# A change to a kernel

A Trainium2 kernel in raw Bass. Each change is traced through the code before it is run; then its result is given, and at the end why.

## The inputs

From the reference program:

~~~python
kernel_name = 'mk_recurrent_d2_jaxref_r8_1ba477'
~~~

The reference program's inputs, by name, type and shape:

~~~text
L0_attn_x: float32 [1, 2048, 256]
L0_attn_W_qkv: float32 [768, 256]
L0_attn_W_out: float32 [256, 256]
L0_ffn_weight: float32 [256, 256]
L0_ffn_bias: float32 [256]
L1_attn_qkv_w: float32 [768, 256]
L1_attn_qkv_b: float32 [768]
L1_attn_out_w: float32 [256, 256]
L1_attn_out_b: float32 [256]
L1_attn_alibi_slopes: float32 [16]
L1_ffn_gate_w: float32 [8, 256]
L1_ffn_gate_b: float32 [8]
L1_ffn_w1: float32 [8, 512, 256]
L1_ffn_b1: float32 [8, 512]
L1_ffn_w2: float32 [8, 256, 256]
L1_ffn_b2: float32 [8, 256]
~~~

## The kernel

This version passes the check below. Parts that the changes do not touch are left out, as marked.

~~~python
from contextlib import ExitStack
import concourse.bass as bass
from concourse import mybir
F32, F16, BF16, I32 = mybir.dt.float32, mybir.dt.float16, mybir.dt.bfloat16, mybir.dt.int32
ALU = mybir.AluOpType
ACT = mybir.ActivationFunctionType
AX = mybir.AxisListType
P = 128
S, D = 2048, 256
H, HD = 16, 16
KK = D // P
NT = S // P
CH = 512
NC = S // CH
TC = CH // P
E, I = 8, 256
WS = 16.0
LN_EPS = 1e-5
L0_EPS = 1e-9
POS = 12
LOADS = (((0, 1, 3), (1, 1, 2), (2, 1, 1)), ((0, 3, 1), (0, 2, 1), (0, 1, 1)))
ROWS_A = POS + 6 * HD
ROWS_B = ROWS_A + 3
ROWS8 = POS * H // 2
ORDER = (0, 1, 2, 3)
PAIRS = H // 2
# ... lines 27 to 31 left out
RING = 8
# ... lines 33 to 35 left out
SLOTS = 256
BLOCKS = (2 * S + E * (SLOTS - 1)) // SLOTS
# ... lines 38 to 53 left out
TURN_AT = {chunk_end(m) - 1 + 5: m for m in range(NC * PAIRS)}
HEADS_AT = {chunk_end(m) - 1 + LEAD + 11: m for m in range(NC * PAIRS)}
BLOCK_AT = {FIRST_BLOCK + EVERY * b: b for b in range(BLOCKS)}
DOWN_AT = {n + 22: b for n, b in BLOCK_AT.items()}
FETCH_AT = {n - 16: b for n, b in BLOCK_AT.items()}
# ... lines 59 to 70 stand in the diff
    return bass.ds(start, size)
def build(nc, x, w_qkv0, w_out0, w_ffn, b_ffn, w_qkv1, b_qk1, b_v1, w_out1, b_out1, slopes, pos_rows, pick,
          masks, ident, sel, table, gate_w, gate_b, w1, b1, w2, b2, out):
    ctx = ExitStack()
    with ctx:
        def sb(name, shape, dt=F32):
            return ctx.enter_context(nc.sbuf_tensor(name, shape, dt))
        def sem(name):
            return ctx.enter_context(nc.semaphore(name))
        XO = sb("XO", [P, NT, D])
        ACC = sb("ACC", [P, NT, D])
        XT = sb("XT", [P, 2, KK, S], F16)
# ... lines 83 to 86 left out
        OPS = sb("OPS", [P, 4, 2, S], BF16)
        PR = sb("PR", [P, RING + 1, CH])
        YT = sb("YT", [P, 2, KK, CH])
        U = sb("U", [P, 2, CH])
        VS = sb("VS", [P, 4, NT, HD + 1])
        WO1 = sb("WO1", [P, KK, D])
        POSR = sb("POSR", [ROWS8, 2, S], BF16)
# ... lines 94 to 97 left out
        SCL = sb("SCL", [ROWS8, 2, 2])
        MASK = sb("MASK", [P, 4, P], BF16)
        IDN = sb("IDN", [P, P])
        SEL = sb("SEL", [P, 2 * HD + 2])
# ... lines 102 to 111 left out
        NAUGHT = PR[:, RING, :].bitcast(F16)[:, 0:2 * D]
# ... lines 113 to 120 left out
        MT = sb("MT", [24, 2, P], BF16)
        RC = sb("RC", [P, 2, TC, 2])
# ... lines 123 to 129 stand in the diff
        EXPERT = sb("EXPERT", [P, 24], I32)
# ... lines 131 to 133 left out
        ops32 = OPS[:, :, :, :].rearrange("p a b s -> p (a b s)").bitcast(F32)
# ... lines 135 to 139 left out
        pr32 = PR[:, :, :].rearrange("p r n -> p (r n)")
# ... lines 141 to 147 left out
        WQG = 3 * D + E
# ... lines 149 to 153 left out
        FULL = u32[:, 768:960].rearrange("p (b e) -> p b e", b=24)
# ... lines 155 to 162 stand in the diff
        XN = ACC
        xt16 = XT[:, :, :, :].rearrange("p a k s -> p (a k s)")
# ... lines 165 to 170 stand in the diff
        XB = [WB[:, b, 1536:2048].bitcast(F16).rearrange("p (j k n) -> p j k n", j=2, k=KK) for b in range(2)]
# ... lines 172 to 175 left out
        FH = vv32[:, 1536:1792].bitcast(F16).rearrange("p (k n) -> p k n", k=KK)
        FL = vv32[:, 1792:2048].bitcast(F16).rearrange("p (k n) -> p k n", k=KK)
        WO0 = vv32[:, 2048:2560].rearrange("p (k n) -> p k n", k=KK)
        WF = vv32[:, 2560:3072].rearrange("p (k n) -> p k n", k=KK)
        QF = vv32[:, 3072:3584].rearrange("p (k n) -> p k n", k=KK)
# ... lines 181 to 186 left out
        QP = [part.bitcast(BF16).rearrange("p (m j n) -> p m j n", m=2, j=3)[:, m] for part in
              (w2flat[:, 2 * WQG:2 * WQG + 1536], TG[:, :, :, :].rearrange("p a b n -> p (a b n)")[:, 0:1536])
              for m in range(2)]
        RIVAL = u32[:, 512:768].rearrange("p (t e f) -> p t e f", t=TC, e=E)
        EQUAL = u32[:, 768:1024].rearrange("p (t e f) -> p t e f", t=TC, e=E)
        PROWS = [w2flat[0:ROWS8, 2 * WQG + 1024 * n:2 * WQG + 1024 * n + 1024].bitcast(BF16) for n in range(2)]
        parts = nc.dram_tensor("qk_parts", (2, 3, D, S), BF16, kind="Internal").ap()
        all_rows = nc.dram_tensor("position_rows", (2, ROWS8, 2, S), BF16, kind="Internal").ap()
        x_rows = nc.dram_tensor("x_rows", (SLOTS * BLOCKS, 2 * D), F16, kind="Internal").ap()
        y_rows = nc.dram_tensor("y_rows", (SLOTS * BLOCKS, D), F32, kind="Internal").ap()
        x1_dram = nc.dram_tensor("x1_rows", (P, NT, D), F32, kind="Internal").ap()
        PS = [ctx.enter_context(nc.psum_tensor(f"bank{i}", [P, CH], F32)) for i in range(8)]
        MTP = PS[7][0:6 * TC, 256:256 + P // 2].bitcast(BF16)
        w_in0, cast_in, w_ffn_in, w_out_in, w_q1_in = (
            sem("w_in0"), sem("cast_in"), sem("w_ffn_in"), sem("w_out_in"), sem("w_q1_in"))
        small_in, const_in, table_in, memset_done, w0h = (
            sem("small_in"), sem("const_in"), sem("table_in"), sem("memset_done"), sem("w0h"))
# ... lines 204 to 213 left out
        nd, nd2, numden, rcp, outT = (
            sem("nd"), sem("nd2"), sem("numden"), sem("rcp"), sem("outT"))
        z_ps, s_ps, z_read, gate_a, gate_mid = (
            sem("z_ps"), sem("s_ps"), sem("z_read"), sem("gate_a"), sem("gate_mid"))
        x1_add, x1_spill, qk_ps, qk_v, qk_p0 = (
# ... lines 219 to 228 stand in the diff
            sem("row_max"), sem("max_part"), sem("mt_ps"), sem("mt_copied"), sem("b_scored"))
        b_exped, pv_done, u_ready, o_ps, o_rc = (
            sem("b_exped"), sem("pv_done"), sem("u_ready"), sem("o_ps"), sem("o_rc"))
        o_normed, up_ps, glu_done, gate_th, gate_read = (
            sem("o_normed"), sem("up_ps"), sem("glu_done"), sem("gate_th"), sem("gate_read"))
        y_ready, ye_ps, ye_copied, carry, ot_ps = (
            sem("y_ready"), sem("ye_ps"), sem("ye_copied"), sem("carry"), sem("ot_ps"))
        count_ps, sorting, xr_high, xr_low = (
            sem("count_ps"), sem("sorting"), sem("xr_high"), sem("xr_low"))
        rows_made, ranked = sem("rows_made"), sem("ranked")
        rows_kept = [sem("rows_kept0"), sem("rows_kept1")]
        first_in = [sem(f"first_in{c}") for c in range(NC)]
        half_added = sem("half_added")
        rows_zero, x_scattered, y_added = sem("rows_zero"), sem("x_scattered"), sem("y_added")
        block_in = [sem("block_in0"), sem("block_in1")]
        y_stored = [sem("y_stored0"), sem("y_stored1")]
# ... lines 245 to 250 left out
        parts_out = [sem(f"parts_out{m}") for m in range(4)]
# ... lines 252 to 254 left out
        mrow = [sem(f"mrow{s}") for s in range(NC)]
        x_in = [sem(f"x_in{c}") for c in range(NC)]
        block = ctx.enter_context(nc.Block())
        def wait(eng, semaphore, count):
            if not (isinstance(count, int) and count <= 0):
                eng.wait_ge(semaphore, count)
# ... lines 261 to 271 left out
        def _(sp):
            def fetch_experts(q):
                for half in range(2):
                    e = 2 * q + half
                    sp.dma_start(raw_of(e), w1[:, 1024 * e:1024 * e + 1024]).then_inc(
                        (last_in if e >= E - 2 else raw_in)[half], 16)
# ... lines 278 to 280 left out
            fetch_experts(0)
# ... lines 282 to 298 stand in the diff
                    fetch_experts(E // 2 - 1)
                sp.wait_ge(x1_add, 2 * c + 2)
                sp.dma_start(x1_dram[:, TC * c:TC * c + TC, :], XO[:, TC * c:TC * c + TC, :]).then_inc(x1_spill, 16)
            def load(h):
                sp.dma_start(OPS[0:POS, h % 4, :, :], all_rows[h // 8, POS * (h % 8):POS * (h % 8) + POS, :, :]).then_inc(
                    opa_in[h // 2 % 2], 16)
                for side in range(2):
                    row = POS
                    for first, parts_of, times_of in LOADS[side]:
                        rows = HD * parts_of * times_of
                        src = parts[side, first:first + parts_of, HD * h:HD * h + HD, :]
                        if times_of > 1:
# ... lines 311 to 331 stand in the diff
                    sp.dma_start(OPS[0:POS, h, :, cols], all_rows[0, POS * h:POS * h + POS, :, cols]).then_inc(first_in[c], 16)
                    for side in range(2):
                        row = POS
                        for first, parts_of, times_of in LOADS[side]:
                            rows = HD * parts_of * times_of
                            src = parts[side, first:first + parts_of, HD * h:HD * h + HD, cols]
                            if times_of > 1:
# ... lines 339 to 344 stand in the diff
                             ONEB[0:3, :].unsqueeze(1).broadcast_to([3, NC, CH])).then_inc(ones_in, 16)
            for m in range(4):
                sp.wait_ge(parts_out[m], 16 * NC)
            load(2)
            load(3)
# ... lines 350 to 356 stand in the diff
                    sp.wait_ge(v_ps, NT)
                    sp.wait_ge(w1l_done, E)
                    sp.wait_ge(b1_prep, 3)
                e = sp.value_load(EXPERT[0:1, b:b + 1], min_val=0, max_val=E - 1)
# ... lines 361 to 366 stand in the diff
            def store_block(b):
                sp.wait_ge(ye_copied, b + 1)
# ... lines 369 to 376 stand in the diff
                    store_block(STORE_AT[n - 1])
# ... lines 378 to 391 left out
        def _(pool):
# ... lines 393 to 447 left out
            for c in range(NC - 1):
# ... lines 449 to 451 left out
                if c + 1 < E // 2 - 1:
                    scale(c + 1)
            back(NC - 1)
# ... lines 455 to 460 stand in the diff
                pool.wait_ge(row_max, m + 1)
                pool.tensor_tensor(NP[:, par, :, 0, :], NM[:, par, :, :], nought, ALU.add).then_inc(max_part, 1)
                pool.wait_ge(max_part, 5 * m + 1)
                pool.tensor_tensor(NR[:, par, 0, :, :], NM[:, par, :, :], NP[:, par, :, 0, :], ALU.subtract).then_inc(max_part, 1)
                pool.wait_ge(max_part, 5 * m + 2)
                pool.tensor_tensor(NP[:, par, :, 1, :], NR[:, par, 0, :, :], nought, ALU.add).then_inc(max_part, 1)
                pool.wait_ge(max_part, 5 * m + 3)
# ... lines 468 to 473 stand in the diff
            pool.wait_ge(v_copied, NT)
# ... lines 475 to 531 left out
        def _(act):
# ... lines 533 to 539 left out
            act.dma_start(BROW[0:1, D:2 * D], b_out1).then_inc(small_in, 16)
            act.dma_start(BROW[0:1, 3 * D:], gate_b).then_inc(small_in, 16)
            act.dma_start(GW[:, :, :], gate_w).then_inc(small_in, 16)
            act.dma_start(BQK[:, :], b_qk1).then_inc(small_in, 16)
            act.dma_start(WO1[:, :, :], w_out1).then_inc(small_in, 16)
# ... lines 545 to 551 stand in the diff
                for k in range(KK):
                    wait(act, xt_ps, k0 + KK * c + k + 1)
                    act.activation(XTH[:, k, ds(CH * c, CH)], PS[k][:, :], ACT.Copy).then_inc(xth, 1)
            def front(c):
                high(c, 0)
                for n, (m, t) in enumerate(((0, 0), (1, 1), (2, 4), (3, 5))):
# ... lines 558 to 566 left out
                    act.activation(RE[:, m, :], bank[:, :], ACT.Relu, scale=1 / WS).then_inc(relus, 1)
            def back(c):
                for r in range(2):
                    wait(act, z_ps, 2 * c + r + 1)
                    if c:
# ... lines 572 to 577 stand in the diff
                    act.activation(W1H[:, 1024 * e:1024 * e + 1024], raw_of(e), ACT.Copy).then_inc(w1h_done, 1)
            front(0)
# ... lines 580 to 600 stand in the diff
            act.wait_ge(phi_q, 2 * NC)
# ... lines 602 to 604 left out
            def values(c, tiles):
# ... lines 606 to 612 left out
            for c in range(NC):
                for m in range(4):
                    side = m // 2
                    wait(act, qk_ps, 4 * c + m + 1)
                    wait(act, qk_r1, 4 * c)
                    scale = 1 / WS if side else HD ** -0.5 / WS
# ... lines 619 to 638 left out
            def gate_tanh(b, f):
# ... lines 640 to 646 stand in the diff
                               bias=BB[:, b % 2, 2, f:f + 1]).then_inc(gate_th, 1)
            def gate_linear(b, f):
# ... lines 649 to 674 stand in the diff
                    act.wait_ge(mrow[(m - 2) % NC], 32 * ((m - 2) // NC + 1))
                act.activation(MT[:, m % 2, :], MTP, ACT.Copy).then_inc(mt_copied, 1)
# ... lines 677 to 699 left out
            for n in range(STEPS):
# ... lines 701 to 705 left out
                for f in range(2):
                    if n - 4 - 9 * f in BLOCK_AT:
# ... lines 708 to 724 stand in the diff
            for n in range(len(END_AT), NT // 2):
                end_out(n)
        @block.vector
        def _(dve):
# ... lines 729 to 785 left out
                    dve.tensor_tensor(FL[:, k, :], PS[6 + k][:, 0:D], FH[:, k, :], ALU.subtract).then_inc(ffn_split, 1)
# ... lines 787 to 793 stand in the diff
                if c:
# ... lines 795 to 797 left out
                if c >= 2:
# ... lines 799 to 804 stand in the diff
                    wait(dve, relus, 4 * c + m + 1)
                    wait(dve, nd2, 2 * c)
                    dve.scalar_tensor_tensor(PH[:, m, :], EX[:, m, :], 1.0, RE[:, m, :], ALU.min, ALU.add)\
# ... lines 808 to 838 left out
            def gated(c):
                for r in range(2):
                    wait(dve, gate_a, 2 * c + r + 1)
                    wait(dve, s_ps, 2 * c + r + 1)
                    dve.scalar_tensor_tensor(GT[:, r, :], PS[6 + r][:, :], 0.5 * HD ** -0.5, GT[:, r, :], ALU.mult, ALU.mult)\
                        .then_inc(gate_mid, 1)
            def next_stats(c):
# ... lines 846 to 852 stand in the diff
                dve.wait_ge(slope_part, 2)
                dve.tensor_copy(SLP[:, 1, :], SLR[:, :]).then_inc(slope_part, 1)
                dve.wait_ge(slope_part, 3)
                dve.tensor_tensor(SLR[:, :], SLR[:, :], SLP[:, 1, :], ALU.subtract).then_inc(slope_part, 1)
                dve.wait_ge(slope_part, 4)
                dve.tensor_copy(SLP[:, 2, :], SLR[:, :]).then_inc(slope_part, 1)
                dve.wait_ge(slope_part, 5)
                for side in range(2):
                    dve.tensor_scalar(SCL[:, side, :], SLP[:, 0, :], PICK[:, side, 0:1], PICK[:, side, 3:4],
                                      ALU.mult, ALU.add).then_inc(scl, 1)
                for j in (1, 2):
                    for side in range(2):
# ... lines 865 to 871 stand in the diff
                    front(c + 1, c + 2 < NC)
# ... lines 873 to 882 left out
            def scale_biases():
                dve.tensor_scalar(B1S[:, :, 0, :], B1[:, :, 0, :], WS, None, ALU.mult).then_inc(b1_prep, 1)
# ... lines 885 to 908 stand in the diff
                    wait(dve, qk_p0, 4 * c + m + 1)
                    wait(dve, qk_p2, 4 * c)
                    dve.tensor_tensor(QR[:, m, :], QV[:, m, :], QP[m][:, 0, :], ALU.subtract).then_inc(qk_r1, 1)
# ... lines 912 to 917 left out
                for m in range(4):
# ... lines 919 to 929 stand in the diff
                dve.wait_ge(gate_th, 2 * b + f + 1)
                dve.scalar_tensor_tensor(GT[:, b % 2, half], TH[:, b % 2, half], 1.0, GT[:, b % 2, half],
                                         ALU.add, ALU.mult).then_inc(glu_done, 1)
            def linear(b, f):
                half = slice(SLOTS * f, SLOTS * f + SLOTS)
# ... lines 935 to 952 stand in the diff
            STEP8, BLOCK24 = E * NT + 8, E * NT + 32
            found = FSLOT.rearrange("p a t -> p (a t)")[:, 0:24]
# ... lines 955 to 1016 stand in the diff
            def reduce_a(tile):
                p, c, j, xq, gg = place_a(tile)
                width = CH if gg < ORDER[c] else P * (xq + 1)
# ... lines 1020 to 1051 left out
            for n in range(STEPS):
                if n < TOTAL:
                    reduce_a(n)
                    ended = ends_of(n)
# ... lines 1056 to 1068 stand in the diff
                    m = HEADS_AT[n - 1]
# ... lines 1070 to 1083 left out
        def _(pe):
            mm = pe.matmul
# ... lines 1086 to 1117 left out
            def back(c):
# ... lines 1119 to 1130 left out
                for r in range(2):
                    wait(pe, z_read, 2 * c + r + 1)
                    wait(pe, outT, 2 * c + 2)
                    for q in range(2):
                        for k in range(KK):
                            last = mm(PS[6 + r][:, D * q:D * q + D], OT0[:, k, P * (2 * r + q):P * (2 * r + q) + P],
# ... lines 1137 to 1144 left out
            for k in range(KK):
                for o in range(KK):
                    last = pe.transpose(PS[6 + k][:, P * o:P * o + P], QF[:, o, P * k:P * k + P], IDN[:, :])
                last.then_inc(ffn_t, 1)
# ... lines 1149 to 1155 stand in the diff
                back(c)
# ... lines 1157 to 1159 left out
            for c in range(NC):
                pe.wait_ge(xth, KK * (NC + c) + KK)
                pe.wait_ge(xtl, KK * (NC + c) + KK)
                for m in range(4):
                    wait(pe, qk_v, 4 * c)
                    cols = slice(P * m, P * m + P)
# ... lines 1166 to 1169 left out
                cols = slice(2 * D, 3 * D + E)
                for t in range(TC):
# ... lines 1172 to 1175 left out
                    if tile >= 2:
                        pe.wait_ge(lg_copied, tile - 1)
                    mm(bank, ONE1[0:1, 1, :], BROW[0:1, 2 * D:], start=True, stop=False)
                    pairs(bank, [lambda k: WQH[:, k, cols], lambda k: WQL[:, k, cols]], x_tile(c, t), False,
                          first=False).then_inc(v_ps, 1)
# ... lines 1181 to 1187 stand in the diff
                last = mm(PS[5][:, SLOTS * part:SLOTS * part + SLOTS], W1B[b % 2][:, wp, col:col + P],
                          XB[b % 2][:, dp, k, :], start=j == 0, stop=j == 5)
                if j == 5:
                    last.then_inc(up_ps, 1)
            def down(b):
                pe.wait_ge(y_ready, 2 * b + 2)
                for q in range(2):
                    for f in range(KK):
                        last = mm(PS[7][:, D * q:D * q + D], YT[:, b % 2, f, P * q:P * q + P], W2B[b % 2][:, f, :],
                                  start=f == 0, stop=f == KK - 1)
                last.then_inc(ye_ps, 1)
            def count_tokens():
                pe.wait_ge(sorting, MARKED)
                pe.wait_ge(gate_mid, 2 * NC)
                pe.wait_ge(lg_copied, NT)
                marks = HOT[:, :, :].rearrange("p e t -> p (e t)")
                mm(PS[6][:, 0:P], MASK[:, 3, :], marks, start=True, stop=True)
# ... lines 1205 to 1227 stand in the diff
                width = CH if gg < a else P * (xq + 1)
# ... lines 1229 to 1239 left out
                last = mm(bank[:, 0:width], OPS[0:ROWS_A, h % 4, 0, P * (TC * a + xq):P * (TC * a + xq) + P],
                          OPS[0:ROWS_A, h % 4, 1, CH * gg:CH * gg + width], start=True, stop=gg < a)
                if gg == a:
                    last = mm(bank[:, P * xq:P * xq + P], MASK[:, 0, :], MASK[:, 2, :], start=False, stop=True)
# ... lines 1244 to 1291 left out
            def end_turn(n):
# ... lines 1293 to 1298 left out
                for k in range(KK):
                    for t in range(2):
                        last = pe.transpose(end_banks(n)[0][:, P * (2 * k + t):P * (2 * k + t) + P],
                                            XO[:, 2 * END_PAIRS[n] + t, P * k:P * k + P], IDN[:, :])
                last.then_inc(ot_ps, 1)
            def end_project(n):
                wait(pe, fin_b, n - 1)
                pe.wait_ge(ot_copied, n + 1)
                for t in range(2):
                    o = end_banks(n)[1][:, D * t:D * t + D]
                    mm(o, ONE1[0:1, 0, :], BROW[0:1, D:2 * D], start=True, stop=False)
                    for k in range(KK):
                        last = mm(o, TQ[:, n % 2, P * (2 * k + t):P * (2 * k + t) + P], WO1[:, k, :],
                                  start=False, stop=k == KK - 1)
                last.then_inc(fin_ps, 1)
            pe.wait_ge(cast_in, 32)
# ... lines 1315 to 1330 stand in the diff
                    if tile >= LAG and (tile - LAG) % QUADS == QUADS - 1:
# ... lines 1332 to 1387 left out
    return table, pos_rows.astype(np.float32), pick, masks.astype(np.float32), np.eye(P, dtype=np.float32), sel
# ... lines 1389 to 1397 left out
    x, wqkv0, wout0, wf, bf, wqkv1, bqkv1, wout1, bout1, slopes, gw, gb, w1, b1, w2, b2 = a
# ... lines 1399 to 1408 left out
    ins, feed = {}, {}
# ... lines 1410 to 1412 left out
        ins[name] = nc.dram_tensor("in_" + name, v.shape, mybir.dt.from_np(v.dtype), kind="ExternalInput").ap()
# ... lines 1414 to 1416 left out
~~~

## The check

Each version is built for the chip and then run in the instruction-level simulator with its race detector on. The run must end, and the outputs must be finite and agree with the reference within bounds. A version can fail by a data race, a semaphore race, a deadlock, NaN or inf, wrong values, a read of memory that it has not written, or a refusal by the build. The simulator fills memory that was never written with NaN and refuses most reads of bytes that still belong to an earlier tile.

## Change 1, to the kernel above

~~~diff
--- before.py
+++ after.py
@@ -59,12 +59,11 @@
 STORE_AT = {n + 1: b for n, b in DOWN_AT.items()}
 STEPS = TOTAL + LEAD
 END_PAIRS = [2 * c + r for c in ORDER for r in range(2)]
-MARKED, GAP, PLACED, EXPERTS_KNOWN, WEIGHED, SORTED = 1, 6, 19, 22, 28, 29
+MARKED, GAP, PLACED, EXPERTS_KNOWN, SORTED = 3, 8, 21, 24, 28
 END_AT = {650: 0, 655: 1, 661: 2, 665: 3, 675: 4, 679: 5}
 ADD_AT = {FIRST_BLOCK + EVERY * BLOCKS + 24 + 3 * n: t
           for n, t in enumerate([2 * q + r for q in END_PAIRS for r in range(2)])}
-GATHERS = 6
-BIAS_AT = {17 + 2 * k: k for k in range(NC + NT // 2)}
+GATHERS = 5
 BANK7 = sorted([(n, 0, m) for n, m in TURN_AT.items()] + [(n, 1, m) for n, m in HEADS_AT.items()]
                + [(n, 2, b) for n, b in DOWN_AT.items()])
 def ds(start, size):
@@ -123,7 +122,6 @@
         GW = sb("GW", [P, KK, E])
         LG = sb("LG", [P, NT, E])
         TOP = sb("TOP", [P, 4, NT])
-        WE = sb("WE", [P, NT, E])
         WTS = sb("WTS", [P, 2, NT])
         HOT = sb("HOT", [P, E, NT], BF16)
         SLOT = sb("SLOT", [P, 2, NT], I32)
@@ -155,8 +153,6 @@
         NBLK, UPTO, BASE = u32[:, 960:968], u32[:, 968:976], u32[:, 976:984]
         FSLOT = u32[:, 984:1016].rearrange("p (a t) -> p a t", a=2)
         WQL = w2flat[:, WQG:2 * WQG].bitcast(F16).rearrange("p (k n) -> p k n", k=KK)
-        WET = pr32[:, 0:S]
-        B2 = pr32[:, S:S + D]
         TAB = pr32[:, S + D:S + D + E * NT + 8 + 24 + E * E]
         TQ = YT[:, 0]
         KVC = YT[:, 0]
@@ -165,6 +161,7 @@
         XR = xt16.rearrange("p (t a d) -> p t a d", t=NT, a=2)
         xt32 = xt16.bitcast(F32)
         YB = xt32[:, 0:1024].rearrange("p (b n) -> p b n", b=2)
+        B2B = xt32[:, 3584:4096].rearrange("p (b d) -> p b d", b=2)
         GB = xt32[:, 1024:1024 + 512 * GATHERS].rearrange("p (g a d) -> p g a d", g=GATHERS, a=2)
         W1B = [WB[:, b, 0:1024].bitcast(F16).rearrange("p (j n) -> p j n", j=2) for b in range(2)]
         W2B = [WB[:, b, 1024:1536].rearrange("p (f d) -> p f d", f=KK) for b in range(2)]
@@ -219,10 +216,9 @@
             sem("x1_add"), sem("x1_spill"), sem("qk_ps"), sem("qk_v"), sem("qk_p0"))
         qk_r1, qk_p1, qk_p2, v_ps = (
             sem("qk_r1"), sem("qk_p1"), sem("qk_p2"), sem("v_ps"))
-        v_copied, lg_copied, gsplit, expd, wet_ps = (
-            sem("v_copied"), sem("lg_copied"), sem("gsplit"), sem("expd"), sem("wet_ps"))
-        wet_copied, b2_ps, acc_init, b1_prep, slope_part = (
-            sem("wet_copied"), sem("b2_ps"), sem("acc_init"), sem("b1_prep"), sem("slope_part"))
+        v_copied, lg_copied, gsplit, expd = (
+            sem("v_copied"), sem("lg_copied"), sem("gsplit"), sem("expd"))
+        b1_prep, slope_part = sem("b1_prep"), sem("slope_part")
         scl, vs_ready, a_scored, a_reduced = (
             sem("scl"), sem("vs_ready"), sem("a_scored"), sem("a_reduced"))
         row_max, max_part, mt_ps, mt_copied, b_scored = (
@@ -282,17 +278,18 @@
             sp.wait_ge(w0l, 1)
             sp.dma_start(STG[:, 0:1536], w_qkv1.rearrange("p k n -> p (k n)")).then_inc(w_q1_in, 16)
             sp.dma_start(TAB[:, :], table).then_inc(table_in, 16)
-            sp.wait_ge(memset_done, 11)
-            for r in range(0, SLOTS * BLOCKS // P, 2):
-                sp.dma_start(x_rows[P * r:P * r + 2 * P, :].rearrange("(r p) c -> p r c", p=P),
-                             NAUGHT[:, :].unsqueeze(1).broadcast_to([P, 2, 2 * D])).then_inc(rows_zero, 16)
-            for n in range(4):
-                sp.wait_ge(rows_made, n + 1)
-                sp.dma_start(all_rows[n // 2, :, n % 2, :], PROWS[n % 2]).then_inc(rows_kept[n % 2], 16)
             for c in range(NC):
                 if c + 2 < E // 2:
                     sp.wait_ge(w1l_done, 2 * c + 2)
                     fetch_experts(c + 1)
+                if c == 0:
+                    sp.wait_ge(memset_done, 11)
+                    for r in range(0, SLOTS * BLOCKS // P, 2):
+                        sp.dma_start(x_rows[P * r:P * r + 2 * P, :].rearrange("(r p) c -> p r c", p=P),
+                                     NAUGHT[:, :].unsqueeze(1).broadcast_to([P, 2, 2 * D])).then_inc(rows_zero, 16)
+                    for n in range(4):
+                        sp.wait_ge(rows_made, n + 1)
+                        sp.dma_start(all_rows[n // 2, :, n % 2, :], PROWS[n % 2]).then_inc(rows_kept[n % 2], 16)
                 if c == 1:
                     sp.wait_ge(wq1l, 1)
                     sp.wait_ge(rows_zero, 16 * (SLOTS * BLOCKS // P // 2))
@@ -311,21 +308,8 @@
                             src = src.broadcast_to([times_of, HD, S])
                         sp.dma_start(OPS[row:row + rows, h % 4, side, :], src).then_inc(opa_in[h // 2 % 2], 16)
                         row += rows
-            def rows_out(m):
-                p, a = m // NC, ORDER[m % NC]
-                sp.wait_ge(mt_copied, m + 1)
-                for j in range(2):
-                    sp.dma_start(OPS[ROWS_A:ROWS_B, (2 * p + j) % 4, 0, CH * a:CH * a + CH].rearrange(
-                        "j (q t) -> j q t", q=TC), MT[3 * TC * j:3 * TC * j + 3 * TC, m % 2, :]).then_inc(mrow[m % NC], 16)
-            sp.wait_ge(rows_kept[0], 32)
-            sp.wait_ge(rows_kept[1], 32)
-            for c in range(NC):
+            def first_load(c):
                 cols = slice(CH * c, CH * c + CH)
-                for m in range(4):
-                    side, half = m // 2, m % 2
-                    sp.wait_ge(qk_p2, 4 * c + m + 1)
-                    sp.dma_start(parts[side, :, half * P:half * P + P, cols].rearrange("j f t -> f j t"),
-                                 QP[m]).then_inc(parts_out[m], 16)
                 sp.wait_ge(parts_out[0], 16 * c + 16)
                 sp.wait_ge(parts_out[2], 16 * c + 16)
                 for h in range(2):
@@ -339,6 +323,18 @@
                                 src = src.broadcast_to([times_of, HD, CH])
                             sp.dma_start(OPS[row:row + rows, h, side, cols], src).then_inc(first_in[c], 16)
                             row += rows
+            sp.wait_ge(rows_kept[0], 32)
+            sp.wait_ge(rows_kept[1], 32)
+            for c in range(NC):
+                cols = slice(CH * c, CH * c + CH)
+                for m in range(4):
+                    side, half = m // 2, m % 2
+                    sp.wait_ge(qk_p2, 4 * c + m + 1)
+                    sp.dma_start(parts[side, :, half * P:half * P + P, cols].rearrange("j f t -> f j t"),
+                                 QP[m]).then_inc(parts_out[m], 16)
+                if c:
+                    first_load(c - 1)
+            first_load(NC - 1)
             sp.wait_ge(memset_done, 11)
             for h in range(4):
                 sp.dma_start(OPS[ROWS_A:ROWS_B, h, 1, :].rearrange("j (q t) -> j q t", q=NC),
@@ -350,7 +346,7 @@
             def fetch_block(b):
                 par = b % 2
                 if b >= 2:
-                    sp.wait_ge(ye_ps, b - 1)
+                    sp.wait_ge(ye_copied, b - 1)
                 if b == 0:
                     sp.wait_ge(sorting, EXPERTS_KNOWN)
                     sp.wait_ge(x_scattered, 16 * 2 * NT)
@@ -361,6 +357,7 @@
                 sp.dma_start(W1B[par][:, 0, :], W1H[:, ds(1024 * e, 1024)]).then_inc(block_in[par], 16)
                 sp.dma_start(W1B[par][:, 1, :], W1L[:, ds(1024 * e, 1024)]).then_inc(block_in[par], 16)
                 sp.dma_start(W2B[par].unsqueeze(1), w2[:, ds(e, 1), :, :]).then_inc(block_in[par], 16)
+                sp.dma_start(B2B[:, par, :], b2[ds(e, 1), :].broadcast_to([P, D])).then_inc(block_in[par], 16)
                 sp.dma_start(BB[:, par, :, :].unsqueeze(1), B1S[:, ds(e, 1), :, :]).then_inc(block_in[par], 16)
                 sp.dma_start_transpose(XB[par].rearrange("p j k n -> p (j k) n"),
                                        x_rows[SLOTS * b:SLOTS * b + SLOTS, :]).then_inc(block_in[par], 16)
@@ -369,8 +366,6 @@
                 sp.dma_start(y_rows[SLOTS * b:SLOTS * b + SLOTS, :].rearrange("(q p) d -> p q d", p=P),
                              YB[:, b % 2, :].rearrange("p (q d) -> p q d", d=D)).then_inc(y_stored[b % 2], 16)
             for n in range(STEPS):
-                if n - 1 in TURN_AT:
-                    rows_out(TURN_AT[n - 1])
                 if n in FETCH_AT:
                     fetch_block(FETCH_AT[n])
                 if n - 1 in STORE_AT:
@@ -455,6 +450,12 @@
             rstd(2 * NC, ds(TC * (NC - 1), TC))
             def head_values(h):
                 pool.tensor_copy(VS[:, h % 4, :, 0:HD], VV[:, :, HD * h:HD * h + HD]).then_inc(vs_ready, 1)
+            def rows_out(m):
+                p, a = m // NC, ORDER[m % NC]
+                pool.wait_ge(mt_copied, m + 1)
+                for j in range(2):
+                    pool.dma_start(OPS[ROWS_A:ROWS_B, (2 * p + j) % 4, 0, CH * a:CH * a + CH].rearrange(
+                        "j (q t) -> j q t", q=TC), MT[3 * TC * j:3 * TC * j + 3 * TC, m % 2, :]).then_inc(mrow[m % NC], 16)
             nought = NIL[:, 0:1].unsqueeze(1).broadcast_to([P, 2, TC])
             def maxima(m):
                 par = m % 2
@@ -468,6 +469,7 @@
                 pool.tensor_tensor(NR[:, par, 1, :, :], NR[:, par, 0, :, :], NP[:, par, :, 1, :], ALU.subtract).then_inc(max_part, 1)
                 pool.wait_ge(max_part, 5 * m + 4)
                 pool.tensor_tensor(NP[:, par, :, 2, :], NR[:, par, 1, :, :], nought, ALU.add).then_inc(max_part, 1)
+                rows_out(m)
             scale(E // 2 - 1)
             pool.wait_ge(w1l_done, E - 2)
             low_parts(E // 2 - 1)
@@ -545,7 +547,6 @@
             act.dma_start(B1[:, :, :, :], b1).then_inc(small_in, 16)
             act.dma_start(SLB[:, :], slopes).then_inc(small_in, 16)
             act.dma_start(PICK[:, :, :], pick).then_inc(small_in, 16)
-            act.dma_start(B2[0:E, :], b2).then_inc(small_in, 16)
             act.wait_ge(w_in0, 16)
             act.activation(W0H[:, :, :].rearrange("p k n -> p (k n)"), STG[:, 0:1536], ACT.Copy, scale=WS).then_inc(w0h, 1)
             def high(c, k0):
@@ -572,6 +573,14 @@
                         wait(act, x1_add, 2 * c - 1 + r)
                     act.activation(TH[:, r, :], PS[6 + r][:, :], ACT.Tanh, scale=0.5)
                     act.activation(GT[:, r, :], PS[6 + r][:, :], ACT.Copy).then_inc(z_read, 1)
+            def position_rows():
+                act.wait_ge(scl, 6)
+                act.wait_ge(cast_in, 32)
+                for n in range(4):
+                    if n >= 2:
+                        act.wait_ge(rows_kept[n % 2], 16)
+                    act.activation(PROWS[n % 2], POSR[:, n % 2, :], ACT.Copy, scale=SCL[:, n % 2, n // 2:n // 2 + 1])\
+                        .then_inc(rows_made, 1)
             def high_parts(q):
                 for e in (2 * q, 2 * q + 1):
                     act.wait_ge(w1_scaled, e + 1)
@@ -580,21 +589,16 @@
             for k in range(KK):
                 act.wait_ge(ffn_t, k + 1)
                 act.activation(FH[:, k, :], PS[6 + k][:, 0:D], ACT.Copy).then_inc(ffn_h, 1)
-            act.wait_ge(scl, 6)
-            act.wait_ge(cast_in, 32)
-            for n in range(4):
-                if n >= 2:
-                    act.wait_ge(rows_kept[n % 2], 16)
-                act.activation(PROWS[n % 2], POSR[:, n % 2, :], ACT.Copy, scale=SCL[:, n % 2, n // 2:n // 2 + 1])\
-                    .then_inc(rows_made, 1)
             for c in range(NC - 1):
                 front(c + 1)
                 if c == 0:
                     act.wait_ge(w_q1_in, 16)
                     act.activation(WQH[:, :, 0:3 * D], STG3, ACT.Copy, scale=WS).then_inc(wq1h, 1)
-                    act.wait_ge(small_in, 16 * 11)
+                    act.wait_ge(small_in, 16 * 10)
                     act.activation(WQH[:, :, 3 * D:], GW[:, :, :], ACT.Copy, scale=WS).then_inc(wq1h, 1)
                 high_parts(c)
+                if c == 0:
+                    position_rows()
                 back(c)
             back(NC - 1)
             high(0, KK * NC)
@@ -640,7 +644,7 @@
                 half = slice(SLOTS * f, SLOTS * f + SLOTS)
                 act.wait_ge(up_ps, 4 * b + 2 * f + 2)
                 if f == 0:
-                    act.wait_ge(block_in[b % 2], 80 * (b // 2 + 1))
+                    act.wait_ge(block_in[b % 2], 96 * (b // 2 + 1))
                     if b >= 2:
                         act.wait_ge(y_ready, 2 * b - 2)
                 act.activation(TH[:, b % 2, half], PS[5][:, 0:SLOTS], ACT.Tanh, scale=0.851 / WS,
@@ -649,26 +653,11 @@
                 half = slice(SLOTS * f, SLOTS * f + SLOTS)
                 act.activation(GT[:, b % 2, half], PS[5][:, 0:SLOTS], ACT.Identity,
                                bias=BB[:, b % 2, 0, f:f + 1]).then_inc(gate_read, 1)
-            def expert_out(b):
-                act.wait_ge(ye_ps, b + 1)
-                if b == 0:
-                    act.wait_ge(x_scattered, 16 * 2 * NT)
-                if b >= 2:
-                    act.wait_ge(y_stored[b % 2], 16 * (b // 2))
-                act.activation(YB[:, b % 2, :], PS[7][:, :], ACT.Copy).then_inc(ye_copied, 1)
             act.wait_ge(v_ps, NT)
             for r in range(NT // 2):
                 act.activation(XR[:, 2 * r:2 * r + 2, 0, :], XN[:, 2 * r:2 * r + 2, :], ACT.Copy).then_inc(xr_high, 1)
             act.wait_ge(sorting, GAP)
             act.activation(TOP[:, 3, :], TOP[:, 2, :], ACT.Exp).then_inc(expd, 1)
-            act.wait_ge(qk_r1, 4 * NC)
-            def routing_rows(c):
-                act.wait_ge(wet_ps, c + 1)
-                act.activation(WET[0:E, CH * c:CH * c + CH], PS[4 + c % 2][0:E, :], ACT.Copy).then_inc(wet_copied, 1)
-            def start_sums(r):
-                act.wait_ge(b2_ps, r + 1)
-                act.activation(ACC[:, 2 * r:2 * r + 2, :].rearrange("p t d -> p (t d)"), PS[4 + r % 2][:, :],
-                               ACT.Copy).then_inc(acc_init, 1)
             def max_rows(m):
                 act.wait_ge(mt_ps, m + 1)
                 if m >= 2:
@@ -708,17 +697,8 @@
                         gate_tanh(BLOCK_AT[n - 4 - 9 * f], f)
                     if n - 5 - 9 * f in BLOCK_AT:
                         gate_linear(BLOCK_AT[n - 5 - 9 * f], f)
-                if n - 1 in DOWN_AT:
-                    expert_out(DOWN_AT[n - 1])
                 if n - 1 in TURN_AT:
                     max_rows(TURN_AT[n - 1])
-                if n - 1 in BIAS_AT:
-                    if BIAS_AT[n - 1] == NC:
-                        act.wait_ge(xr_low, NT // 2)
-                    if BIAS_AT[n - 1] < NC:
-                        routing_rows(BIAS_AT[n - 1])
-                    else:
-                        start_sums(BIAS_AT[n - 1] - NC)
                 if n - 1 in END_AT:
                     end_out(END_AT[n - 1])
             chunk_out(NC * PAIRS - 1)
@@ -787,7 +767,7 @@
             def split_next_weights():
                 dve.wait_ge(wq1h, 2)
                 dve.scalar_tensor_tensor(WQL[:, :, 0:3 * D], STG3, WS, WQH[:, :, 0:3 * D], ALU.mult, ALU.subtract).then_inc(wq1l, 1)
-                dve.wait_ge(small_in, 16 * 11)
+                dve.wait_ge(small_in, 16 * 10)
                 dve.scalar_tensor_tensor(WQL[:, :, 3 * D:], GW[:, :, :], WS, WQH[:, :, 3 * D:], ALU.mult, ALU.subtract).then_inc(wq1l, 1)
                 dve.tensor_scalar(BQK[:, 0:2], BQK[:, 0:2], HD ** -0.5, None, ALU.mult).then_inc(gsplit, 1)
             def front(c, more):
@@ -799,6 +779,7 @@
                     gated(c - 2)
                 if c == 1:
                     ternary_low()
+                    prepare()
                 if c == 2:
                     split_next_weights()
                 for m in range(2):
@@ -846,7 +827,7 @@
                 wait(dve, x1_add, 2 * c + 2)
                 norm_stats(c, NC)
             def prepare():
-                dve.wait_ge(small_in, 16 * 11)
+                dve.wait_ge(small_in, 16 * 10)
                 dve.tensor_copy(SLP[:, 0, :], SLB[:, :]).then_inc(slope_part, 1)
                 dve.wait_ge(slope_part, 1)
                 dve.tensor_tensor(SLR[:, :], SLB[:, :], SLP[:, 0, :], ALU.subtract).then_inc(slope_part, 1)
@@ -865,7 +846,6 @@
                         dve.wait_ge(scl, 2 * j)
                         dve.scalar_tensor_tensor(SCL[:, side, :], SLP[:, j, :], PICK[:, side, j:j + 1], SCL[:, side, :],
                                                  ALU.mult, ALU.add).then_inc(scl, 1)
-            prepare()
             front(0, True)
             for c in range(NC):
                 if c + 1 < NC:
@@ -885,24 +865,27 @@
                 dve.tensor_scalar(B1S[:, :, 2, :], B1[:, :, 0, :], 0.851, None, ALU.mult).then_inc(b1_prep, 1)
                 dve.tensor_scalar(B1S[:, :, 1, :], B1[:, :, 1, :], 1.0, WS, ALU.add, ALU.mult).then_inc(b1_prep, 1)
             RANK, TMP, FIRST, SECOND = RT[:, 0], RT[:, 1], RT[:, 2], RT[:, 3]
-            def rank(c):
+            def rank(c, k):
                 tiles = slice(TC * c, TC * c + TC)
                 own = LG[:, tiles, :].unsqueeze(3).broadcast_to([P, TC, E, E])
                 other = LG[:, tiles, :].unsqueeze(2).broadcast_to([P, TC, E, E])
                 lower = TAB[:, E * NT + 32:].rearrange("p (e f) -> p e f", e=E).unsqueeze(1).broadcast_to([P, TC, E, E])
-                dve.wait_ge(lg_copied, TC * c + TC)
-                if c == 0:
+                if c == 0 and k == 0:
                     dve.wait_ge(table_in, 16)
+                if k == 0:
+                    dve.wait_ge(lg_copied, TC * c + TC)
+                wait(dve, ranked, 5 * c + k)
+                if k == 0:
+                    ins = dve.tensor_tensor(RIVAL, other, own, ALU.is_gt)
+                elif k == 1:
+                    ins = dve.tensor_tensor(EQUAL, other, own, ALU.is_equal)
+                elif k == 2:
+                    ins = dve.tensor_tensor(EQUAL, EQUAL, lower, ALU.mult)
+                elif k == 3:
+                    ins = dve.tensor_tensor(RIVAL, RIVAL, EQUAL, ALU.add)
                 else:
-                    dve.wait_ge(ranked, 5 * c)
-                dve.tensor_tensor(RIVAL, other, own, ALU.is_gt).then_inc(ranked, 1)
-                dve.tensor_tensor(EQUAL, other, own, ALU.is_equal).then_inc(ranked, 1)
-                dve.wait_ge(ranked, 5 * c + 2)
-                dve.tensor_tensor(EQUAL, EQUAL, lower, ALU.mult).then_inc(ranked, 1)
-                dve.wait_ge(ranked, 5 * c + 3)
-                dve.tensor_tensor(RIVAL, RIVAL, EQUAL, ALU.add).then_inc(ranked, 1)
-                dve.wait_ge(ranked, 5 * c + 4)
-                dve.tensor_reduce(RANK[:, tiles, :], RIVAL, AX.X, ALU.add).then_inc(ranked, 1)
+                    ins = dve.tensor_reduce(RANK[:, tiles, :], RIVAL, AX.X, ALU.add)
+                ins.then_inc(ranked, 1)
             norm_apply(1, NC)
             for c in range(NC):
                 for m in range(4):
@@ -919,11 +902,8 @@
                     wait(dve, qk_p1, 4 * c + m + 1)
                     dve.tensor_tensor(QP[m][:, 2, :], QR[:, m, :], QP[m][:, 1, :], ALU.subtract).then_inc(qk_p2, 1)
                 if c:
-                    rank(c - 1)
-            rank(NC - 1)
-            for place, which in enumerate((FIRST, SECOND)):
-                dve.wait_ge(ranked, 5 * NC)
-                dve.tensor_scalar(which, RANK, float(place), None, ALU.is_equal).then_inc(ranked, 1)
+                    for k in range(5):
+                        rank(c - 1, k)
             def glu(b, f):
                 half = slice(SLOTS * f, SLOTS * f + SLOTS)
                 dve.wait_ge(gate_read, 2 * b + f + 1)
@@ -935,18 +915,24 @@
                 dve.wait_ge(glu_done, 2 * b + f + 1)
                 dve.scalar_tensor_tensor(YT[:, b % 2, f, 0:SLOTS], PS[5][:, SLOTS:2 * SLOTS], BB[:, b % 2, 1, f:f + 1],
                                          GT[:, b % 2, half], ALU.add, ALU.mult).then_inc(y_ready, 1)
+            def expert_out(b):
+                dve.wait_ge(ye_ps, b + 1)
+                if b == 0:
+                    dve.wait_ge(x_scattered, 16 * 2 * NT)
+                if b >= 2:
+                    dve.wait_ge(y_stored[b % 2], 16 * (b // 2))
+                dve.scalar_tensor_tensor(YB[:, b % 2, :].rearrange("p (q d) -> p q d", d=D),
+                                         B2B[:, b % 2:b % 2 + 1, :].broadcast_to([P, 2, D]), 2 * WS ** 2,
+                                         PS[7][:, :].rearrange("p (q d) -> p q d", d=D), ALU.mult, ALU.add).then_inc(ye_copied, 1)
             def add_experts(n):
                 t = ADD_AT[n]
                 place = list(ADD_AT).index(n)
                 dve.wait_ge(y_gathered[place % GATHERS], 32 * (place // GATHERS + 1))
-                if place == 0:
-                    dve.wait_ge(acc_init, NT // 2)
-                for a in range(2):
-                    if a:
-                        dve.wait_ge(half_added, place + 1)
-                    dve.scalar_tensor_tensor(
-                        ACC[:, t, :], GB[:, place % GATHERS, a, :], WTS[:, a, t:t + 1],
-                        ACC[:, t, :], ALU.mult, ALU.add).then_inc(y_added if a else half_added, 1)
+                dve.tensor_scalar(ACC[:, t, :], GB[:, place % GATHERS, 0, :], WTS[:, 0, t:t + 1], None, ALU.mult)\
+                    .then_inc(half_added, 1)
+                dve.wait_ge(half_added, place + 1)
+                dve.scalar_tensor_tensor(ACC[:, t, :], GB[:, place % GATHERS, 1, :], WTS[:, 1, t:t + 1],
+                                         ACC[:, t, :], ALU.mult, ALU.add).then_inc(y_added, 1)
             run3 = RUN.rearrange("p (e t) -> p e t", e=E)
             place3 = PLACE.rearrange("p (e t) -> p e t", e=E)
             over = TMP.rearrange("p t e -> p (t e)")[:, 0:8 * E].rearrange("p (e j) -> p e j", e=E)
@@ -955,62 +941,59 @@
             def sort(k):
                 if k:
                     dve.wait_ge(sorting, k)
-                else:
-                    dve.wait_ge(ranked, 5 * NC + 2)
                 if k == 0:
+                    dve.wait_ge(ranked, 5 * NC)
+                    ins = dve.tensor_scalar(FIRST, RANK, 0.0, None, ALU.is_equal)
+                elif k == 1:
+                    ins = dve.tensor_scalar(SECOND, RANK, 1.0, None, ALU.is_equal)
+                elif k == 2:
                     ins = dve.tensor_tensor(HOT[:, :, :], FIRST.rearrange("p t e -> p e t"),
                                             SECOND.rearrange("p t e -> p e t"), ALU.add)
-                elif k in (1, 3):
-                    ins = dve.tensor_tensor(TMP, (FIRST, SECOND)[k // 2], LG[:, :, :], ALU.mult)
-                elif k in (2, 4):
-                    ins = dve.tensor_reduce(TOP[:, k // 2 - 1, :], TMP, AX.X, ALU.add)
-                elif k == 5:
+                elif k in (3, 5):
+                    ins = dve.tensor_tensor(TMP, (FIRST, SECOND)[k // 2 - 1], LG[:, :, :], ALU.mult)
+                elif k in (4, 6):
+                    ins = dve.tensor_reduce(TOP[:, k // 2 - 2, :], TMP, AX.X, ALU.add)
+                elif k == 7:
                     ins = dve.tensor_tensor(TOP[:, 2, :], TOP[:, 1, :], TOP[:, 0, :], ALU.subtract)
-                elif k == 6:
+                elif k == 8:
                     dve.wait_ge(count_ps, 1)
                     ins = dve.tensor_tensor_scan(RUN, TAB[:, 0:E * NT], PS[6][:, P:2 * P], 0.0, ALU.mult, ALU.add)
-                elif k == 7:
+                elif k == 9:
                     ins = dve.tensor_tensor(PLACE, RUN, PS[6][:, P:2 * P], ALU.subtract)
-                elif k == 8:
+                elif k == 10:
                     ins = dve.tensor_tensor(over, run3[:, :, NT - 1:NT].broadcast_to([P, E, 8]),
                                             TAB[:, E * NT:STEP8].unsqueeze(1).broadcast_to([P, E, 8]), ALU.is_gt)
-                elif k == 9:
+                elif k == 11:
                     ins = dve.tensor_reduce(NBLK, over, AX.X, ALU.add)
-                elif k == 10:
+                elif k == 12:
                     ins = dve.tensor_tensor_scan(UPTO, ONES[:, 0:1].broadcast_to([P, E]), NBLK, 0.0, ALU.mult, ALU.add)
-                elif k == 11:
+                elif k == 13:
                     ins = dve.tensor_tensor(BASE, UPTO, NBLK, ALU.subtract)
-                elif k == 12:
+                elif k == 14:
                     ins = dve.tensor_tensor(PLACE, PLACE, PS[6][:, 0:P], ALU.add)
-                elif k == 13:
+                elif k == 15:
                     ins = dve.scalar_tensor_tensor(place3, BASE.unsqueeze(2).broadcast_to([P, E, NT]), float(SLOTS), place3,
                                                    ALU.mult, ALU.add)
-                elif k in (14, 16):
-                    ins = dve.tensor_tensor(TMP, (FIRST, SECOND)[k // 2 - 7], place3.rearrange("p e t -> p t e"), ALU.mult)
-                elif k in (15, 17):
-                    ins = dve.tensor_reduce(FSLOT[:, k // 2 - 7, :], TMP, AX.X, ALU.add)
-                elif k == 18:
+                elif k in (16, 18):
+                    ins = dve.tensor_tensor(TMP, (FIRST, SECOND)[k // 2 - 8], place3.rearrange("p e t -> p t e"), ALU.mult)
+                elif k in (17, 19):
+                    ins = dve.tensor_reduce(FSLOT[:, k // 2 - 8, :], TMP, AX.X, ALU.add)
+                elif k == 20:
                     ins = dve.tensor_copy(SLOT[:, :, :], FSLOT)
-                elif k == 19:
+                elif k == 21:
                     ins = dve.tensor_tensor(FULL, UPTO.unsqueeze(1).broadcast_to([P, 24, E]),
                                             TAB[:, STEP8:BLOCK24].unsqueeze(2).broadcast_to([P, 24, E]), ALU.is_le)
-                elif k == 20:
+                elif k == 22:
                     ins = dve.tensor_reduce(found, FULL, AX.X, ALU.add)
-                elif k == 21:
+                elif k == 23:
                     ins = dve.tensor_scalar(EXPERT[:, :], found, float(E - 1), None, ALU.min)
-                elif k == 22:
+                elif k == 24:
                     dve.wait_ge(expd, 1)
                     ins = dve.tensor_scalar(TOP[:, 0, :], TOP[:, 3, :], 1.0, None, ALU.add)
-                elif k == 23:
+                elif k == 25:
                     ins = dve.reciprocal(TOP[:, 1, :], TOP[:, 0, :])
-                elif k == 24:
+                elif k == 26:
                     ins = dve.tensor_tensor(TOP[:, 2, :], TOP[:, 3, :], TOP[:, 1, :], ALU.mult)
-                elif k == 25:
-                    ins = dve.tensor_tensor(TMP, FIRST, TOP[:, 1, :].unsqueeze(2).broadcast_to([P, NT, E]), ALU.mult)
-                elif k == 26:
-                    ins = dve.tensor_tensor(RANK, SECOND, TOP[:, 2, :].unsqueeze(2).broadcast_to([P, NT, E]), ALU.mult)
-                elif k == 27:
-                    ins = dve.tensor_tensor(WE[:, :, :], TMP, RANK, ALU.add)
                 else:
                     ins = dve.tensor_scalar(WTS[:, :, :], TOP[:, 1:3, :], 0.5 / WS ** 2, None, ALU.mult)
                 ins.then_inc(sorting, 1)
@@ -1056,13 +1039,17 @@
                     if ended is not None:
                         row_maxima(ended)
                 for k in (2 * n, 2 * n + 1):
-                    if k < SORTED:
-                        sort(k)
+                    if k < 5:
+                        rank(NC - 1, k)
+                    elif k < 5 + SORTED:
+                        sort(k - 5)
                 for f in range(2):
                     if n - 6 - 9 * f in BLOCK_AT:
                         glu(BLOCK_AT[n - 6 - 9 * f], f)
                     if n - 7 - 9 * f in BLOCK_AT:
                         linear(BLOCK_AT[n - 7 - 9 * f], f)
+                if n - 1 in DOWN_AT:
+                    expert_out(DOWN_AT[n - 1])
                 if n in ADD_AT:
                     add_experts(n)
                 if n - 1 in HEADS_AT:
@@ -1149,7 +1136,7 @@
             for c in range(NC - 1):
                 front(c + 1)
                 if c == 0:
-                    pe.wait_ge(small_in, 16 * 11)
+                    pe.wait_ge(small_in, 16 * 10)
                     pe.wait_ge(ffn_split, 2)
                     pe.wait_ge(w_out_in, 16)
                     pe.wait_ge(memset_done, 11)
@@ -1181,7 +1168,7 @@
             def up(b, f, part, j):
                 if part == 0 and j == 0:
                     if f == 0:
-                        pe.wait_ge(block_in[b % 2], 80 * (b // 2 + 1))
+                        pe.wait_ge(block_in[b % 2], 96 * (b // 2 + 1))
                     wait(pe, y_ready, 2 * b + f)
                 k, (wp, dp) = j // 3, ((0, 0), (1, 0), (0, 1))[j % 3]
                 col = ((part * 2 + f) * KK + k) * P
@@ -1205,23 +1192,6 @@
                 mm(PS[6][:, P:2 * P], ONEB[:, 0:P], marks, start=True, stop=True).then_inc(count_ps, 1)
             pe.wait_ge(qk_v, 4 * NC)
             pe.wait_ge(lg_copied, NT)
-            def turn_routing(c):
-                pe.wait_ge(sorting, WEIGHED)
-                if c >= 2:
-                    pe.wait_ge(wet_copied, c - 1)
-                for t in range(TC):
-                    last = pe.transpose(PS[4 + c % 2][0:E, P * t:P * t + P], WE[:, TC * c + t, :], IDN[:, :])
-                last.then_inc(wet_ps, 1)
-            def output_biases(r):
-                if r == 0:
-                    pe.wait_ge(wet_copied, NC)
-                if r >= 2:
-                    pe.wait_ge(acc_init, r - 1)
-                for q in range(2):
-                    tile = 2 * r + q
-                    last = mm(PS[4 + r % 2][:, D * q:D * q + D], WET[0:E, P * tile:P * tile + P], B2[0:E, :],
-                              start=True, stop=True)
-                last.then_inc(b2_ps, 1)
             def score_a(tile):
                 p, c, j, xq, gg = place_a(tile)
                 h, a = 2 * p + j, ORDER[c]
@@ -1315,16 +1285,11 @@
             for n in range(STEPS):
                 if n < TOTAL:
                     score_a(n)
-                    if n in BIAS_AT:
-                        if BIAS_AT[n] < NC:
-                            turn_routing(BIAS_AT[n])
-                        else:
-                            output_biases(BIAS_AT[n] - NC)
-                if n == 1:
+                if n == 6:
                     count_tokens()
                 if n == LEAD:
-                    pe.wait_ge(acc_init, NT // 2)
                     pe.wait_ge(w1l_done, E)
+                    pe.wait_ge(xr_low, NT // 2)
                 if n >= LEAD:
                     tile = n - LEAD
                     score_b(tile)
~~~

### Trace

1. Hunks, in order.
 - Constants: MARKED/GAP/PLACED/EXPERTS_KNOWN/SORTED become 3/8/21/24/28. WEIGHED and BIAS_AT go, GATHERS goes 6→5.
 - WE, WET, B2 go. `B2B = xt32[:, 3584:4096]` arrives.
 - Semaphores gsplit/expd stay; wet_*, b2_ps, acc_init go.
 - SP: zeroing of x_rows and storing of position rows move into `c == 0`.
 - SP: `first_load(c - 1)` is delayed by one chunk. rows_out moves to pool inside maxima(m).
 - fetch_block: waits ye_copied, adds a B2B DMA. block_in target 80→96.
 - ACT: b2 load goes (small_in 11→10), position_rows moves after high_parts(0), expert_out and the bias path go.
 - DVE: prepare moves into front(1), rank is split in five with the last chunk in the step loop, sort is renumbered, expert_out arrives, add_experts starts ACC.
 - PE: bias path goes, count_tokens at n == 6, the LEAD wait becomes xr_low.

2. Sort numbers. sort(2) writes HOT, so sorting becomes 3 = MARKED. sort(7) writes the difference, 8 = GAP. sort(20) writes SLOT, 21 = PLACED. sort(23) writes EXPERT, 24. sort(27) is the `else` with WTS, 28 = SORTED. The selectors hold: k=3 gives 3//2-1=0, k=5 gives 1; k=4 writes TOP row 0, k=6 row 1; k=16 and 18 give 0 and 1; k=17 and 19 give 0 and 1.

3. Does the split rank/sort sequence stall? At step n DVE runs indices 2n and 2n+1; indices 0..4 are rank(3, k), 5..32 are sort. rank(3,0) waits ranked 15, rank(3,4) ends at 20, and sort(0) waits `5 * NC` = 20. MARKED is reached at index 7, n=3. GAP is index 12, n=6. sort(8), index 13, n=6, waits count_ps. PE does score_a(6), then count_tokens, which needs sorting 3 from DVE's n=3. No cycle there.

4. ACT waits GAP before its step loop, so it stays out until DVE's n=6. The first chunk has 2·4·1 = 8 tiles, and its turn is four steps after the last, n=12. PE's printed transposes that need ACT come at that turn or later, so ACT may wait. PLACED now falls at index 25, n=12. If pool scatters before maxima(0), PE may be held in the turn of step 12, but `score_a(n)` is first in the step, so DVE can still reduce tile 12 and reach PLACED. Pool's own order is left out; either order runs with an end of 8.

5. Does removing acc_init at LEAD expose TAB, which lies at pr32 2304..2528, inside ring slot 4? The old code waited at LEAD for the last output_biases, issued at 17+2·11=39, so LEAD is at least 39. DVE's last TAB read is sort(21), index 26, n=13. Score banks number at most eight, so PE's later score_a must have passed a reduction well after n=13. The left-out waits in score_a carry that order. PS[4] and PS[5] lose their bias readers; the older ACT reads there precede xr_high in ACT order, and the Trainium skill states ScalarE is strict FIFO, so a pool xr_low that follows xr_high covers them. The removed qk_r1 wait guarded WET's write to the ring; the ring's exp writes come after PE's LEAD.

6. B2B. XT is 8192 F16 per partition, 4096 fp32. YB takes 0..1024, GB 1024..1024+512·5=3584, B2B 3584..4096: exact and disjoint. XR used these bytes; fetch_block(0) waits `x_scattered, 16 * 2 * NT`, so scatter reads are finished. Block b≥2 waits `ye_copied, b - 1`, meaning expert_out(b-2) has read this parity. For b=2 it is 1, for b=22 it is 21. Six DMAs give 96, and both waits use 96. DVE's read follows ye_ps, whose PE chain waited for block_in.

7. expert_out operands. Input 0 is SBUF broadcast [P,2,D], input 1 is PS[7], output is SBUF YB. The Trainium skill allows one PSUM tensor input on VectorE, so this is legal. The value is b2·512 + product; WTS carries 0.5/256 = 1/512, so the bias returns with weight 1 times the gate. Padding rows gain a bias but no slot points at them. y_stored for b≥2 is waited at 16·(b//2): b=2 gives 16, correct.

8. add_experts. The first operation overwrites ACC, the second adds after half_added place+1. XN is ACC; its readers were ended through XR and x_scattered before any gather. No seed is needed.

9. Delayed first_load. Chunk c's stores on parts_out[0] are issued before the wait for 16·c. Could chunk c's increments meet the wait for c-1? SP issues chunk c only after qk_p2 4c+m+1, which follows rewriting QP[m]; QP has one buffer per m, so that write must follow the earlier store's completion. The rewriting wait is left out, but without it the passing kernel would itself race. The wait is already met when the next store starts.

10. rows_out on pool. Two DMAs of 16 give mrow 32 per round, as ACT's wait counts. max_part's fifth increment comes before the block, so PE's turn is free. Could pool, held until the turn's copy, starve PE? The hold lasts about five steps; head values and gathers are prefetched work, and five gather slots at three steps each give about fifteen steps. Pool's loop is left out, so this cannot be fully closed.

11. position_rows. ACT at n=2 waits rows_kept 16; SP reaches that store after w1l_done 2, which needs low parts 0 on pool; ACT's high_parts(0) is already issued. A cycle would need pool to wait for ACT's back(0) before low_parts(0). Those pool lines (449-451) are left out. scl 6 comes from DVE's prepare in front(1), which depends on small_in 160 with ten loads, not on ACT's later work.

12. Bank 7. BANK7 sorts heads before down at an equal step, whereas DVE runs expert_out before heads. A coincidence of HEADS_AT and DOWN_AT could lock; FIRST_BLOCK and EVERY are left out, so none is shown.

13. Weighing. Numbers, bytes and counts agree everywhere printed. The riskiest new access is the B2B load over XR and old biases, closed by the x_scattered wait and `sp.wait_ge(ye_copied, b - 1)`. The remaining danger is deadlock from steps 10 to 12, resting on unseen lines. The forecast is a pass.

Verdict before the run: it passes the check (chance of passing: 70 in 100).

### Result

The version passed the check. It also gave the right result on a Trainium2 chip.

## Why change 1 passed

A near version failed with a data race:

~~~text
RaceCondition: Single-core race (core 0)
WRITE(XT) without proper synchronization with prior op READ(XT) which is DVE instruction #438, but this WRITE is only synchronized with DVE instructions through #433. The current op is SDMA packets on HWDGE queue of SP (qSPDynamicHW) engines 0,1,2,3,4,5,6,7,8,9,10,11,12,13,14,15 (#150 on engine 0).
Prior Instruction I-5233 : DVE TensorTensor wait:S[x_scattered]>=512 out=[dt.float32@XT_set:[[4096, 128], [1, 512]]] in=[dt.float32@bank7_set:[[512, 128], [1, 512]], dt.float32@XT_set+3584:[[4096, 128], [0, 2], [1, 256]]] op=AluOpType.add  update:S[ye_copied]++1
[cut]
~~~

From that version to this one:

~~~diff
--- before.py
+++ after.py
@@ -347,5 +347,5 @@
                 par = b % 2
                 if b >= 2:
-                    sp.wait_ge(ye_ps, b - 1)
+                    sp.wait_ge(ye_copied, b - 1)
                 if b == 0:
                     sp.wait_ge(sorting, EXPERTS_KNOWN)
@@ -922,6 +922,7 @@
                 if b >= 2:
                     dve.wait_ge(y_stored[b % 2], 16 * (b // 2))
-                dve.tensor_tensor(YB[:, b % 2, :].rearrange("p (q d) -> p q d", d=D), PS[7][:, :].rearrange("p (q d) -> p q d", d=D),
-                                  B2B[:, b % 2:b % 2 + 1, :].broadcast_to([P, 2, D]), ALU.add).then_inc(ye_copied, 1)
+                dve.scalar_tensor_tensor(YB[:, b % 2, :].rearrange("p (q d) -> p q d", d=D),
+                                         B2B[:, b % 2:b % 2 + 1, :].broadcast_to([P, 2, D]), 2 * WS ** 2,
+                                         PS[7][:, :].rearrange("p (q d) -> p q d", d=D), ALU.mult, ALU.add).then_inc(ye_copied, 1)
             def add_experts(n):
                 t = ADD_AT[n]
~~~

The easiest break is reuse of `B2B`. `B2B = xt32[:, 3584:4096]` holds two halves of 256, and `par = b % 2` sends block 2 to the half of block 0. The other operands that `fetch_block` loads are read by PE, ACT or earlier DVE work. `B2B` is read last, in `expert_out`, after PE has raised `ye_ps`.

The near version waited `sp.wait_ge(ye_ps, b - 1)`. For b = 2 a value of 1 says that PE's matmuls of block 0 ended, not that DVE read the bias. The message shows this: the prior read is DVE #438 at `XT_set+3584`, 256 elements repeated twice, with `S[x_scattered]>=512`, the b = 0 branch (16·2·16 = 512). The SP write was ordered only through DVE #433. The writer is likely block 2's `B2B` load, which the message does not name.

`sp.wait_ge(ye_copied, b - 1)` closes it, since `ye_copied` is raised by that very read. The rule, a DMA's write must be ordered after the last engine read of the bytes it overwrites, fits the message.

The `2 * WS ** 2` factor is separate: `WTS` carries 0.5/256 = 1/512, so an unscaled bias would shrink by 512.

The trace in hindsight. Step 6 decided it: it took `ye_copied` as proof that `expert_out(b-2)` had read the same parity, giving 1 for b = 2 and 21 for b = 22. The near run confirms that this is the live risk. Step 7 also found why the factor 512 is needed.

One count in step 4 is off: `chunk_end(m) - 1 + 5` puts the turn five steps after the chunk's last tile, not four; its n = 12 still follows from an end of 8, and nothing rests on the slip. 

Step 5 rested on left-out waits in `score_a` and on a guess at what the removed `qk_r1` wait guarded. Step 8 rested on unprinted gather order, step 9 on an unprinted wait before `QP` is rewritten. Steps 10 to 12 left pool order and a bank 7 coincidence open. The pass settles that this kernel neither raced nor hung in the simulator; the separate chip run gave the right result.

To carry over. When a double-buffered load gains an operand whose reader is a later engine, check that the refill is ordered after that reader's last read (here by `ye_copied`, raised by the read itself) and not only after the matmul before it.
